# A change to a kernel

A Trainium2 kernel in raw Bass. Each change is traced through the code before it is run; then its result is given, and at the end why.

## The inputs

The reference program's inputs, by name, type and shape:

~~~text
x: float32 [4, 256, 128]
ctx_1024: float32 [4, 512, 128]
mask_BxS2_bk0: bool [4, 512]
mask_BxSxS2_bk1: bool [4, 256, 512]
L0_xattn_Wq: float32 [128, 128]
L0_xattn_bq: float32 [128]
L0_xattn_Wkv: float32 [256, 128]
L0_xattn_bkv: float32 [256]
L0_xattn_qn_w: float32 [8]
L0_xattn_qn_b: float32 [8]
L0_xattn_kn_w: float32 [8]
L0_xattn_kn_b: float32 [8]
L0_xattn_Wo: float32 [128, 128]
L0_xattn_bo: float32 [128]
L0_ffn_Wq: float32 [128, 128]
L0_ffn_bq: float32 [128]
L0_ffn_Wk: float32 [128, 128]
L0_ffn_bk: float32 [128]
L0_ffn_Wv: float32 [128, 128]
L0_ffn_bv: float32 [128]
L0_ffn_Wo: float32 [128, 128]
L0_ffn_bo: float32 [128]
L0_ffn_gW: float32 [128, 8]
L0_ffn_gb: float32 [8]
L0_ffn_W1: float32 [8, 128, 256]
L0_ffn_b1: float32 [8, 256]
L0_ffn_W2: float32 [8, 256, 128]
L0_ffn_b2: float32 [8, 128]
L0_ffn_ln1_g: float32 [128]
L0_ffn_ln1_b: float32 [128]
L0_ffn_ln2_g: float32 [128]
L0_ffn_ln2_b: float32 [128]
L1_xattn_Wq: float32 [128, 16, 8]
L1_xattn_bq: float32 [16, 8]
L1_xattn_Wk: float32 [128, 16, 8]
L1_xattn_bk: float32 [16, 8]
L1_xattn_Wv: float32 [128, 16, 8]
L1_xattn_bv: float32 [16, 8]
L1_xattn_Wo: float32 [16, 8, 128]
L1_xattn_bo: float32 [128]
L1_ffn_w_router: float32 [128, 8]
L1_ffn_b_router: float32 [8]
L1_ffn_w1: float32 [8, 128, 512]
L1_ffn_b1: float32 [8, 512]
L1_ffn_w2: float32 [8, 512, 128]
L1_ffn_b2: float32 [8, 128]
~~~

## The kernel

This version passes the check below. Parts that the changes do not touch are left out, as marked.

~~~python
import concourse.bass as bass
from concourse import mybir
from contextlib import ExitStack
F32 = mybir.dt.float32
BF16 = mybir.dt.bfloat16
U8 = mybir.dt.uint8
U32 = mybir.dt.uint32
ALU = mybir.AluOpType
ACT = mybir.ActivationFunctionType
AX = mybir.AxisListType
P = 128
B, SQ, SK, D = 4, 256, 512, 128
H, DH = 16, 8
TOK = B * SQ
NT = TOK // P
HU = 4
UPB = H // HU
UNITS = B * UPB
QT = SQ // P
E = 8
CH = 512
QPART = (0, 0, 0, 1, 1, 2)
KPART = (0, 1, 2, 0, 1, 0)
K_RUNS = ((0, 3), (3, 2), (5, 1))
ROW_MASK, ROW_MAX = 64, 96
KROWS = ROW_MAX + 1
VW = 32
MASKED = -(2.0 ** 99)
LOWEST = -3.0e38
ISQ = DH ** -0.5
class Phase:
    def __init__(self, name, nk, sem, qk_norm, mask):
        self.name, self.nk, self.qk_norm, self.mask = name, nk, qk_norm, mask
        self.kw = nk * P
        kc = B * self.kw // CH
        jobs = []
        for c in range(kc):
            jobs.append(("k", c))
            if c < TOK // CH:
                jobs.append(("q", c))
        self.jobs = jobs
        self.vt = B * nk
        s = lambda what: sem(f"{name}_{what}")
        self.w_loaded = s("w_loaded")
        self.proj_ready = s("proj_ready")
        self.u_ready = qk_norm and s("u_ready")
        self.cent_ready = qk_norm and s("cent_ready")
        self.sq_ready = qk_norm and s("sq_ready")
        self.var_ready = qk_norm and s("var_ready")
        self.sd_ready = qk_norm and s("sd_ready")
        self.full_ready = s("full_ready")
        self.hi_ready = s("hi_ready")
        self.rest_ready = s("rest_ready")
        self.mid_ready = s("mid_ready")
        self.parts_ready = s("parts_ready")
        self.kept = [s(f"kept{r}") for r in range(2)]
        self.placed = s("placed")
        self.maskrow_placed = mask != "full" and s("maskrow_placed")
        self.v_ps = s("v_ps")
        self.v_ready = s("v_ready")
        self.v_masked = mask == "key" and s("v_masked")
        self.vcur_ready = s("vcur_ready")
        self.max_ps = s("max_ps")
        self.max_done = s("max_done")
        self.max_row = s("max_row")
        self.max_placed = [s(f"max_placed{r}") for r in range(2)]
        self.st_ps = s("st_ps")
        self.exp_done = s("exp_done")
        self.pv_done = s("pv_done")
        self.o_ready = s("o_ready")
        self.ot_ps = s("ot_ps")
        self.rd_ready = s("rd_ready")
        self.norm_done = s("norm_done")
        self.att_ps = s("att_ps")
        self.att_ready = s("att_ready")
        self.out_ps = s("out_ps")
        self.out_done = s("out_done")
def batches(a, j):
    kind, c = a.jobs[j]
    w = a.kw if kind == "k" else SQ
    return range(c * CH // w, (c + 1) * CH // w), w
def kept_total(a, j):
    return sum(16 * len(batches(a, i)[0]) for i in range(j % 2, j + 1, 2))
def placed_total(a):
    return sum(16 * len(batches(a, j)[0]) * len(K_RUNS if a.jobs[j][0] == "k" else QPART)
               for j in range(len(a.jobs)))
class NormSemaphores:
    def __init__(self, sem):
        self.var_ready = sem("norm_var_ready")
        self.sd_ready = sem("norm_sd_ready")
        self.done = sem("norm_done")
        self.t_ps = sem("norm_t_ps")
        self.t_ready = sem("norm_t_ready")
class Norm:
    def __init__(self, i, halves_before, tiles_before, shared):
        self.i, self.half0, self.tile0 = i, halves_before, tiles_before
        self.var_ready, self.sd_ready, self.done = shared.var_ready, shared.sd_ready, shared.done
        self.t_ps, self.t_ready = shared.t_ps, shared.t_ready
class GateSemaphores:
    def __init__(self, sem):
        self.logit_ps = sem("gate_logit_ps")
        self.shifted = sem("gate_shifted")
        self.gate_exp = sem("gate_exp")
        self.weight_ready = sem("gate_weight_ready")
        self.wt_ps = sem("gate_wt_ps")
        self.wt_ready = sem("gate_wt_ready")
        self.b2_ps = sem("gate_b2_ps")
        self.acc_ready = sem("gate_acc_ready")
class Moe:
    def __init__(self, i, ft, sem, gates, act, topk):
        self.i, self.ft, self.act, self.topk, self.gates = i, ft, act, topk, gates
        s = lambda what: sem(f"moe{i}_{what}")
        self.small_loaded = s("small_loaded")
        self.w_loaded = [s(f"w_loaded{r}") for r in range(2)]
        self.up_ps = s("up_ps")
        self.hid_ready = s("hid_ready")
        self.down_ps = s("down_ps")
        self.down_done = s("down_done")
def build(nc, I, out):
    ctx = ExitStack()
    with ctx:
        sb = lambda name, shape, dt=F32: ctx.enter_context(nc.sbuf_tensor(name, shape, dt))
        sem = lambda name: ctx.enter_context(nc.semaphore(name))
        PS = ctx.enter_context(nc.psum_tensor("PS", [P, 8, CH], F32))
        Kop = sb("Kop", [P, B * H, SK], BF16)
        Qop = sb("Qop", [P, B * H, SQ], BF16)
        Kself = Kop[:].rearrange("p a (c k) -> p (a c) k", k=SQ)[:, 0:B * H, :]
        scratch = sb("scratch", [P, 16 * CH])
        X = sb("X", [P, NT, D])
        XN = sb("XN", [P, NT, D])
        XB = sb("XB", [P, NT, D])
# ... lines 132 to 134 left out
        parts = sb("parts", [P, 2, 3, CH], BF16)
        Vall = sb("Vall", [P, B * H, 4, DH + 1])
        Vcur = sb("Vcur", [P, 2, 4, HU, VW])
        mqk = sb("mqk", [P, B * QT, SK], BF16)
        mkq = sb("mkq", [P, B * 2, 2 * SQ], BF16)
        osb = sb("osb", [P, 2, SQ])
        mst = sb("mst", [P, 2, 32], BF16)
        mtr = sb("mtr", [P, 2, 32], BF16)
        ident = sb("ident", [P, P])
        identb = sb("identb", [P, P], BF16)
# ... lines 145 to 165 left out
        W = {}
# ... lines 167 to 184 left out
        prob = scratch[:].rearrange("p (r c) -> p r c", r=2)
# ... lines 186 to 190 left out
        pool_rows = sem("pool_rows")
# ... lines 192 to 198 left out
        A = [Phase("ax", 4, sem, True, "key"), Phase("as", 2, sem, False, None),
# ... lines 200 to 203 left out
        N = [Norm(i, 2 * (i - (i > 3)), NT * i + (i > 2), norms) for i in range(6)]
        gate_sems = GateSemaphores(sem)
        M = [Moe(0, 2, sem, gate_sems, ACT.Relu, 2), Moe(1, 4, sem, gate_sems, ACT.Gelu, 1)]
        identb_ready = sem("identb_ready")
        mqk_ready = sem("mqk_ready")
        bcast = lambda ap, n: ap.partition_broadcast(n)
        kept_q = nc.dram_tensor("kept_q", (B, 3 * DH, H, SQ), BF16, kind="Internal").ap()
        kept_k = {nk: nc.dram_tensor(f"kept_k{nk}", (B, 3 * DH, H, nk * P), BF16, kind="Internal").ap()
# ... lines 212 to 214 left out
        def _(sp):
# ... lines 216 to 236 left out
            def place_parts(a):
                def place(j):
                    sp.wait_ge(a.kept[j % 2], kept_total(a, j))
                    k = a.jobs[j][0] == "k"
                    op = (Kop if a.nk == 4 else Kself) if k else Qop
                    back = (kept_k[a.nk] if k else kept_q)
                    for b in batches(a, j)[0]:
                        for first, n in (K_RUNS if k else [(t, 1) for t in range(len(QPART))]):
                            part = (KPART if k else QPART)[first]
                            sp.dma_start(op[first * DH:(first + n) * DH, b * H:(b + 1) * H, :],
                                         back[b, part * DH:(part + n) * DH, :, :]).then_inc(a.placed, 16)
                for j, (kind, c) in enumerate(a.jobs):
# ... lines 249 to 251 left out
                    for i, b in enumerate(bs):
                        sp.dma_start(back[b].rearrange("(s d) h t -> (d h) s t", s=3),
                                     parts[:, j % 2, :, i * w:(i + 1) * w]).then_inc(a.kept[j % 2], 16)
                    if j:
                        place(j - 1)
                place(len(a.jobs) - 1)
            def place_max(a, u, par, half):
                sp.wait_ge(a.max_row, u + 1)
                for g in range(4):
                    dst = Qop[ROW_MAX:ROW_MAX + 1, bass.ds(u * HU, HU), :].rearrange(
                        "o h (q g j) -> o (h q) g j", q=QT, g=4)[:, :, g, :]
                    sp.dma_start(dst, mtr[32 * g:32 * g + HU * QT, par, :]).then_inc(a.max_placed[par], 16)
            def attention(a):
                if a.mask == "key":
                    sp.wait_ge(maskrow_ready, 1)
                    for h in range(H):
                        sp.dma_start(
                            Kop[ROW_MASK:ROW_MASK + 1, :, :].rearrange("o (b h) k -> o b h k", h=H)[:, :, h, :],
                            maskrow.rearrange("o (b k) -> o b k", b=B)).then_inc(a.maskrow_placed, 16)
                place_parts(a)
                place_max(a, 0, 0, 0)
                place_max(a, 1, 1, 0)
                with sp.Fori(1, UNITS // 2) as k:
                    place_max(a, 2 * k, 0, k)
                    place_max(a, 2 * k + 1, 1, k)
            def experts(i, m):
                def load(e, slot, name):
                    w = m.ft * P
                    sp.dma_start(w1s[:, slot, 0:w + m.ft], I[f"w1{i}"][bass.ds(e, 1), :, :].rearrange("e p f -> p (e f)")).then_inc(m.w_loaded[slot], 16)
                    sp.dma_start(w2s[:, slot, 0:w], I[f"w2{i}"][bass.ds(e, 1), :, :].rearrange("e p f -> p (e f)")).then_inc(m.w_loaded[slot], 16)
                load(0, 0, "")
                load(1, 1, "")
                with sp.Fori(1, E // 2) as k:
                    sp.wait_ge(m.down_ps, (2 * k - 1) * NT)
                    load(2 * k, 0, "")
                    sp.wait_ge(m.down_ps, 2 * k * NT)
                    load(2 * k + 1, 1, "")
            attention(A[0])
            sp.wait_ge(A[0].pv_done, UNITS)
            sp.dma_start(mkq_raw, I["mask1_kq"]).then_inc(masks_loaded, 16)
            sp.wait_ge(zerorow_ready, 1)
            for h in range(H):
                sp.dma_start(
                    Kop[ROW_MASK:ROW_MASK + 1, :, :].rearrange("o (b h) k -> o b h k", h=H)[:, :, h, :],
                    zrow.rearrange("o (b k) -> o b k", b=B)).then_inc(A[1].maskrow_placed, 16)
            attention(A[1])
            sp.wait_ge(A[1].pv_done, UNITS)
            experts(0, M[0])
            sp.wait_ge(M[0].down_ps, E * NT)
            attention(A[2])
            sp.wait_ge(A[2].pv_done, UNITS)
            experts(1, M[1])
            sp.wait_ge(M[1].down_done, E * NT)
            sp.dma_start(out.rearrange("(t p) d -> p t d", p=P), XB[:]).then_inc(stored, 16)
            sp.wait_ge(stored, 16)
        @block.gpsimd
        def _(pool):
            nc.gpsimd.memset(Qop[32:64, :, :].bitcast(F32), 0.0).then_inc(pool_rows, 1)
            pool.wait_ge(pool_rows, 1)
            nc.gpsimd.memset(Qop[64:96, :, :], 1.0).then_inc(pool_rows, 1)
            pool.wait_ge(pool_rows, 2)
            nc.gpsimd.memset(Kop[96:128, 0:32, :], -1.0).then_inc(pool_rows, 1)
            pool.wait_ge(pool_rows, 3)
            nc.gpsimd.memset(Vcur[:], 0.0)
            nc.gpsimd.memset(mst[:], 0.0)
            nc.gpsimd.memset(eps6[:], 1e-6)
            nc.gpsimd.memset(zrow, 0.0).then_inc(zerorow_ready, 1)
            for e in range(E):
                nc.gpsimd.memset(iota[:, e:e + 1], float(e))
            nc.gpsimd.memset(Vall[:], 1.0).then_inc(pool_const, 1)
            pool.wait_ge(masks_loaded, 16 * 3)
            nc.gpsimd.tensor_scalar(mqk[:], mraw, MASKED, None,
                                    ALU.mult).then_inc(mqk_ready, 1)
            def stage(a, u, par, first=False):
                if not first:
                    pool.wait_ge(a.pv_done, u - 1)
                src = Vall[:, bass.ds(u * HU, HU), 0:a.nk, :].rearrange("p h k d -> p k h d")
                last = nc.gpsimd.tensor_copy(Vcur[:, par, 0:a.nk, :, 0:DH + 1], src)
                last.then_inc(a.vcur_ready, 1)
            for a in A:
                if a.mask == "key":
                    pool.wait_ge(a.v_ready, a.vt)
                    pool.wait_ge(dve_const, 1)
                    for t in range(a.vt):
                        b, k = divmod(t, a.nk)
                        v = Vall[:, b * H:(b + 1) * H, k, :]
                        nc.gpsimd.tensor_scalar(v, v, keep[:, t:t + 1], None, ALU.mult).then_inc(a.v_masked, 1)
                    pool.wait_ge(a.v_masked, a.vt)
                else:
                    pool.wait_ge(a.v_ready, a.vt)
                stage(a, 0, 0, True)
                stage(a, 1, 1, True)
                with pool.Fori(1, UNITS // 2) as k:
                    stage(a, 2 * k, 0)
                    stage(a, 2 * k + 1, 1)
                if a.mask == "key":
                    pool.wait_ge(a.vcur_ready, UNITS)
                    nc.gpsimd.memset(Vall[:], 1.0).then_inc(pool_const, 1)
        @block.scalar
        def _(act):
            def norm_sd(n):
                act.wait_ge(n.var_ready, n.i + 1)
                nc.scalar.activation(sd[:], veps[:], ACT.Sqrt).then_inc(n.sd_ready, 1)
            def norm_transposed(n):
                for half in range(2):
                    act.wait_ge(n.t_ps, n.half0 + half + 1)
                    nc.scalar.copy(xT[:, half * CH:(half + 1) * CH], PS[:, 6 + half, :]).then_inc(n.t_ready, 1)
            def prepare(a):
                nj = len(a.jobs)
                if a.qk_norm:
                    act.wait_ge(pool_const, 1)
                    for j in range(nj):
                        act.wait_ge(a.cent_ready, j + 1)
                        nc.scalar.copy(cbuf[:, j, :], PS[:, j, :])
                        nc.scalar.activation(ubuf[:, j, :], PS[:, j, :], ACT.Square).then_inc(a.sq_ready, 1)
                    for j in range(nj):
                        act.wait_ge(a.var_ready, j + 1)
                        nc.scalar.activation(ubuf[:, j, :], PS[:, j, :], ACT.Sqrt, bias=eps6[:]).then_inc(a.sd_ready, 1)
                for j in range(nj):
                    r = j % 2
                    act.wait_ge(a.full_ready, j + 1)
                    if j >= 2:
                        act.wait_ge(a.kept[r], kept_total(a, j - 2))
                    nc.scalar.copy(parts[:, r, 0, :], ubuf[:, j, :]).then_inc(a.hi_ready, 1)
                    act.wait_ge(a.rest_ready, j + 1)
                    nc.scalar.copy(parts[:, r, 1, :], rbuf[:, r, :]).then_inc(a.mid_ready, 1)
            def exps(a, u, par, first=False):
                if not first:
                    act.wait_ge(a.pv_done, u - 1)
                for i in range(a.nk):
                    act.wait_ge(a.st_ps, u * a.nk + i + 1)
                    bank = 2 + 2 * (i % 2)
                    nc.scalar.activation(prob[:, par, i * 2 * CH:(i + 1) * 2 * CH],
                                         PS[:, bank:bank + 2, :], ACT.Exp).then_inc(a.exp_done, 1)
            def evacuate(a, u, par, first=False):
                act.wait_ge(a.pv_done, u + 1)
                if not first:
                    act.wait_ge(a.ot_ps, u - 1)
                nc.scalar.copy(osb[:, par, :], PS[:, 6, 0:SQ]).then_inc(a.o_ready, 1)
            def attention(i, a):
                exps(a, 0, 0, True)
                exps(a, 1, 1, True)
                evacuate(a, 0, 0, True)
                exps(a, 2, 0)
                evacuate(a, 1, 1, True)
                with act.Fori(1, UNITS // 2 - 1) as k:
                    exps(a, 2 * k + 1, 1)
                    evacuate(a, 2 * k, 0)
                    exps(a, 2 * k + 2, 0)
                    evacuate(a, 2 * k + 1, 1)
                exps(a, UNITS - 1, 1)
                evacuate(a, UNITS - 2, 0)
                evacuate(a, UNITS - 1, 1)
                for half in range(2):
                    act.wait_ge(a.att_ps, half + 1)
                    nc.scalar.mul(xT[:, half * CH:(half + 1) * CH], PS[:, half, :],
                                  ISQ if i == 2 else 1.0).then_inc(a.att_ready, 1)
            def gates(m):
                act.wait_ge(m.gates.shifted, m.i + 1)
                nc.scalar.activation(gl[1][:], gl[0][:], ACT.Exp).then_inc(m.gates.gate_exp, 1)
                act.wait_ge(m.gates.wt_ps, m.i + 1)
                nc.scalar.copy(wT[:].rearrange("e (a c) -> e a c", a=2), PS[0:E, 1:3, :]).then_inc(m.gates.wt_ready, 1)
            def experts(i, m):
                def hidden(e, j, n0):
                    c = j % 2
                    if n0 is not None:
                        act.wait_ge(m.down_ps, n0)
                    for f in range(m.ft):
                        act.wait_ge(m.up_ps, (e * 2 + c) * m.ft + f + 1)
                        bank = (j * m.ft + f) % 4
                        nc.scalar.activation(hid[:, c, f, :], PS[:, bank, :], m.act,
                                             bias=w1s[:, j // 2, m.ft * P + f:m.ft * P + f + 1]).then_inc(m.hid_ready, 1)
# ... lines 424 to 454 left out
        def _(dve):
            steps = [0]
            def link(ins):
                steps[0] += 1
                ins.then_inc(dve_step, 1)
                dve.wait_ge(dve_step, steps[0])
            def count(ins):
                steps[0] += 1
                ins.then_inc(dve_step, 1)
            def sync():
                dve.wait_ge(dve_step, steps[0])
            V = nc.vector
            def over_tiles(t):
                return t[:].unsqueeze(1).to_broadcast([P, NT, D])
# ... lines 469 to 504 left out
            def split(a, j):
                r = j % 2
                dve.wait_ge(a.hi_ready, j + 1)
                V.tensor_tensor(rbuf[:, r, :], ubuf[:, j, :], parts[:, r, 0, :],
                                ALU.subtract).then_inc(a.rest_ready, 1)
                dve.wait_ge(a.mid_ready, j + 1)
                V.tensor_tensor(parts[:, r, 2, :], rbuf[:, r, :], parts[:, r, 1, :],
                                ALU.subtract).then_inc(a.parts_ready, 1)
            def values(i, a):
                if i == 0:
                    dve.wait_ge(pool_const, 1)
                if i == 1:
                    dve.wait_ge(pool_const, 2)
                for t in range(a.vt):
                    b, k = divmod(t, a.nk)
                    if t % 4 == 0:
                        dve.wait_ge(a.v_ps, t // 4 + 1)
                    V.tensor_tensor(Vall[:, b * H:(b + 1) * H, k, 0:DH],
                                    PS[:, 6 + t // 4 % 2, t % 4 * D:(t % 4 + 1) * D].rearrange("p (h d) -> p h d", d=DH),
                                    W[f"bv{i}"][:].rearrange("p (h d) -> p h d", d=DH), ALU.add).then_inc(a.v_ready, 1)
            def maxima(a, u, par, first=False):
                if not first:
                    dve.wait_ge(a.max_row, u - 1)
                for s in range(2 * a.nk):
                    dve.wait_ge(a.max_ps, u * 2 * a.nk + s + 1)
                    if a.nk == 4:
                        V.tensor_reduce(mst[:, par, s:s + 1], PS[:, s % 2, :], AX.X, ALU.max).then_inc(a.max_done, 1)
                    else:
                        hp, q = divmod(s, 2)
                        V.tensor_reduce(mst[:, par, 4 * hp + q:4 * hp + q + 3:2],
                                        PS[:, s % 2, :].rearrange("p (h k) -> p h k", h=2), AX.X,
                                        ALU.max).then_inc(a.max_done, 1)
                dve.wait_ge(a.max_done, (u + 1) * 2 * a.nk)
                if not first:
                    dve.wait_ge(a.max_placed[par], (u - par) * 32)
                V.transpose(mtr[:, par, :], mst[:, par, :]).then_inc(a.max_row, 1)
            def normalise(a, u, par, first=False):
                dve.wait_ge(a.ot_ps, u + 1)
                o = PS[:, 7, :].rearrange("p (r q h c) -> p r q h c", r=2, q=QT, h=HU)[:, 0]
                rd = rden[:, par, :].rearrange("p (q h) -> p q h", q=QT)
                V.reciprocal(rd, o[:, :, :, DH]).then_inc(a.rd_ready, 1)
                dve.wait_ge(a.rd_ready, u + 1)
                dst = att[:, bass.ds(u // UPB, 1), :, bass.ds(u % UPB * HU * DH, HU * DH)].rearrange(
                    "p b q (h d) -> p (b q) h d", h=HU)
                V.tensor_tensor(dst, o[:, :, :, 0:DH],
                                rd.unsqueeze(3).to_broadcast([P, QT, HU, DH]), ALU.mult).then_inc(a.norm_done, 1)
            def attention(i, a):
                maxima(a, 0, 0, True)
                maxima(a, 1, 1, True)
                maxima(a, 2, 0)
                maxima(a, 3, 1)
                maxima(a, 4, 0)
                if i == 0:
                    dve.wait_ge(mqk_ready, 1)
                normalise(a, 0, 0)
                with dve.Fori(1, UNITS // 2 - 2) as k:
                    maxima(a, 2 * k + 3, 1)
                    normalise(a, 2 * k - 1, 1)
                    maxima(a, 2 * k + 4, 0)
                    normalise(a, 2 * k, 0)
                maxima(a, UNITS - 1, 1)
                for u in range(UNITS - 5, UNITS):
                    normalise(a, u, u % 2)
            def project_out(i, a, res, dst):
                for t in range(NT):
                    dve.wait_ge(a.out_ps, t // 4 + 1)
                    V.tensor_tensor(dst[:, t, :], PS[:, 2 + t // 4, t % 4 * D:(t % 4 + 1) * D], res[:, t, :],
                                    ALU.add).then_inc(a.out_done, 1)
                dve.wait_ge(a.out_done, NT)
            def gates(i, m, res):
# ... lines 575 to 604 left out
                V.tensor_tensor(XB[:], PS[:, 3:5, :].rearrange("p a (t d) -> p (a t) d", d=D), res[:],
                                ALU.add).then_inc(m.gates.acc_ready, 1)
                dve.wait_ge(m.gates.acc_ready, m.i + 1)
            def experts(i, m):
                def add(e, first=False):
                    for t in range(NT):
                        n = e * NT + t
                        dve.wait_ge(m.down_ps, n + 1)
                        if not first:
                            dve.wait_ge(m.down_done, n + 1 - NT)
                        V.scalar_tensor_tensor(XB[:, t, :], PS[:, 4 + t % 4, 0:D],
                                               gw_[:, t, bass.ds(e, 1)], XB[:, t, :],
                                               ALU.mult, ALU.add).then_inc(m.down_done, 1)
                add(0, True)
                with dve.Fori(1, E) as e:
                    add(e)
                dve.wait_ge(m.down_done, E * NT)
            dve.wait_ge(masks_loaded, 16 * 3)
            V.memset(Kop[32:64, :, :].bitcast(F32), 0.0)
            V.memset(Kop[64:96, :, :].bitcast(F32), 0.0)
            V.memset(Kop[96:128, 32:64, :], -1.0)
            V.tensor_copy(keep[:], keepraw[:]).then_inc(dve_const, 1)
            link(V.tensor_copy(maskrow, maskrow_raw))
            V.tensor_scalar(maskrow, maskrow, 1.0, -MASKED, ALU.subtract, ALU.mult).then_inc(maskrow_ready, 1)
# ... lines 629 to 668 left out
        def _(pe):
            mm = nc.tensor.matmul
            def norm_transpose(n, extra=0):
                pe.wait_ge(const_loaded, 16 * 8)
                for half in range(2):
                    pe.wait_ge(n.done, n.tile0 + 4 * half + 4)
                    if extra:
                        pe.wait_ge(n.done, n.tile0 + NT + extra)
                    for t in range(4 * half, 4 * half + 4):
                        last = nc.tensor.transpose(PS[:, 6 + half, t % 4 * P:(t % 4 + 1) * P], XN[:, t, :], ident[:])
                    last.then_inc(n.t_ps, 1)
            def prepare(i, a, n):
                pe.wait_ge(a.w_loaded, 16 * 8)
                pe.wait_ge(ctx_loaded, 16)
                for j, (kind, c) in enumerate(a.jobs):
                    src = xT if kind == "q" else a.src
                    if j == 0 or src is xT:
                        pe.wait_ge(n.t_ready, n.half0 + 2)
                    mm(PS[:, j, :], W[f"{kind}{i}"][:], src[:, c * CH:(c + 1) * CH], start=True, stop=True).then_inc(a.proj_ready, 1)
                if a.qk_norm:
                    for j in range(len(a.jobs)):
                        pe.wait_ge(a.u_ready, j + 1)
                        mm(PS[:, j, :], cmat[:], ubuf[:, j, :], start=True, stop=True).then_inc(a.cent_ready, 1)
                    for j in range(len(a.jobs)):
                        pe.wait_ge(a.sq_ready, j + 1)
                        mm(PS[:, j, :], gmat[:], ubuf[:, j, :], start=True, stop=True).then_inc(a.var_ready, 1)
                for t in range(a.vt):
                    if t % 4 == 0 and t >= 8:
                        pe.wait_ge(a.v_ready, t - 4)
                    last = mm(PS[:, 6 + t // 4 % 2, t % 4 * D:(t % 4 + 1) * D], a.src[:, t * P:(t + 1) * P],
                              W[f"v{i}"][:], start=True, stop=True)
                    if t % 4 == 3:
                        last.then_inc(a.v_ps, 1)
            def max_slot(a, u, s, par, first=False):
                n = u * 2 * a.nk + s
                if not (first and s < 2):
                    pe.wait_ge(a.max_done, n - 1)
                if a.nk == 4:
                    h, q = divmod(s, 2)
                    full = a.mask == "full"
                    if full:
                        mm(PS[:, s % 2, :], identb[:], mqk[:, bass.ds(u // UPB * QT + q, 1), :].rearrange("p o k -> p (o k)"),
                           start=True, stop=False)
                    last = mm(PS[:, s % 2, :], Qop[0:ROW_MAX, bass.ds(u * HU + h, 1), q * P:(q + 1) * P].rearrange("p o q -> p (o q)"),
                              Kop[0:ROW_MAX, bass.ds(u * HU + h, 1), :].rearrange("p o k -> p (o k)"), start=not full, stop=True)
                else:
                    hp, q = divmod(s, 2)
                    for i in range(2):
                        h = 2 * hp + i
                        last = mm(PS[:, s % 2, i * SQ:(i + 1) * SQ],
                                  Qop[0:ROW_MAX, bass.ds(u * HU + h, 1), q * P:(q + 1) * P].rearrange("p o q -> p (o q)"),
                                  Kself[0:ROW_MAX, bass.ds(u * HU + h, 1), :].rearrange("p o k -> p (o k)"), start=True, stop=True)
                last.then_inc(a.max_ps, 1)
            def score_slot(a, u, s, par, first=False):
                n = u * a.nk + s
                if not (first and s < 2):
                    pe.wait_ge(a.exp_done, n - 1)
                for half in range(2):
                    bank = 2 + 2 * (s % 2) + half
                    if a.mask == "full":
                        mm(PS[:, bank, :], identb[:], mkq[:, bass.ds(u // UPB * 2 + half, 1), :].rearrange("p o k -> p (o k)"),
                           start=True, stop=False, skip_group_check=True)
                    for kk in range(2):
                        if a.nk == 4:
                            h, kt, K = s, 2 * half + kk, Kop
                        else:
                            h, kt, K = 2 * s + half, kk, Kself
                        last = mm(PS[:, bank, kk * SQ:(kk + 1) * SQ],
                                  K[0:KROWS, bass.ds(u * HU + h, 1), kt * P:(kt + 1) * P].rearrange("p o k -> p (o k)"),
                                  Qop[0:KROWS, bass.ds(u * HU + h, 1), :].rearrange("p o q -> p (o q)"),
                                  start=a.mask != "full", stop=True, skip_group_check=True)
                last.then_inc(a.st_ps, 1)
            def value_tile(a, u, par, kt):
                for h in range(HU):
                    last = mm(PS[32 * h:32 * h + 32, 6, 0:SQ], Vcur[:, par, kt, h, :],
                              prob[:, par, (h * a.nk + kt) * SQ:(h * a.nk + kt + 1) * SQ],
                              start=kt == 0, stop=kt == a.nk - 1)
                if kt == a.nk - 1:
                    last.then_inc(a.pv_done, 1)
            def to_tokens(a, u, par, first=False):
                pe.wait_ge(a.o_ready, u + 1)
                if not first:
                    pe.wait_ge(a.norm_done, u)
                for q in range(QT):
                    last = nc.tensor.transpose(PS[:, 7, q * P:(q + 1) * P], osb[:, par, q * P:(q + 1) * P], ident[:])
                last.then_inc(a.ot_ps, 1)
            def step(a, u, par, half, maxes=True, scores=True, values=True, tokens=True, first=False, ftok=False):
                if scores:
                    pe.wait_ge(a.max_placed[par], half * 64 + 64)
                if tokens:
                    to_tokens(a, u - 2, par, ftok)
                for i in range(a.nk):
                    if maxes:
                        max_slot(a, u + 2, 2 * i, par)
                        max_slot(a, u + 2, 2 * i + 1, par)
                    if scores:
                        score_slot(a, u, i, par, first)
                    if values:
                        if i == 0:
                            pe.wait_ge(a.exp_done, u * a.nk)
                            pe.wait_ge(a.vcur_ready, u)
                            if not first_values(u):
                                pe.wait_ge(a.o_ready, u - 1)
                        value_tile(a, u - 1, 1 - par, i)
            def first_values(u):
                return isinstance(u, int) and u == 1
            def attention(i, a):
                pe.wait_ge(a.placed, placed_total(a))
                if i < 2:
                    pe.wait_ge(a.maskrow_placed, 16 * H)
                pe.wait_ge(a.v_ready, a.vt)
                if i == 1:
                    pe.wait_ge(mkq_ready, 1)
                if a.mask == "full":
                    pe.wait_ge(mqk_ready, 1)
                for u in range(2):
                    for s in range(2 * a.nk):
                        max_slot(a, u, s, u % 2, first=u == 0)
                step(a, 0, 0, 0, values=False, tokens=False, first=True)
                step(a, 1, 1, 0, tokens=False)
                step(a, 2, 0, 1, ftok=True)
                with pe.Fori(1, UNITS // 2 - 2) as k:
                    step(a, 2 * k + 1, 1, k)
                    step(a, 2 * k + 2, 0, k + 1)
                step(a, UNITS - 3, 1, UNITS // 2 - 2)
                step(a, UNITS - 2, 0, UNITS // 2 - 1, maxes=False)
                step(a, UNITS - 1, 1, UNITS // 2 - 1, maxes=False)
                step(a, UNITS, 0, 0, maxes=False, scores=False)
                to_tokens(a, UNITS - 1, 1)
                pe.wait_ge(a.norm_done, UNITS)
                for half in range(2):
                    for t in range(4 * half, 4 * half + 4):
                        last = nc.tensor.transpose(PS[:, half, t % 4 * P:(t % 4 + 1) * P], att[:, t // QT, t % QT, :], ident[:])
                    last.then_inc(a.att_ps, 1)
                for t in range(NT):
                    if t % 4 == 0:
                        pe.wait_ge(a.att_ready, t // 4 + 1)
                    last = mm(PS[:, 2 + t // 4, t % 4 * D:(t % 4 + 1) * D], xT[:, t * P:(t + 1) * P], W[f"o{i}"][:],
                       start=True, stop=True)
                    if t % 4 == 3:
                        last.then_inc(a.out_ps, 1)
# ... lines 810 to 825 left out
                def up(e, j, first=False):
                    c = j % 2
                    if c == 0:
                        pe.wait_ge(m.w_loaded[j // 2], (e - j // 2) * 16 + 32)
                    for f in range(m.ft):
                        n = (e * 2 + c) * m.ft + f
                        if not (first and c * m.ft + f < 4):
                            pe.wait_ge(m.hid_ready, n - 3)
                        mm(PS[:, (j * m.ft + f) % 4, :], w1s[:, j // 2, f * P:(f + 1) * P],
                           xT[:, c * CH:(c + 1) * CH], start=True, stop=True).then_inc(m.up_ps, 1)
                def down(e, j, first=False):
                    c = j % 2
                    pe.wait_ge(m.hid_ready, (e * 2 + c + 1) * m.ft)
                    for t in range(4):
                        n = e * NT + 4 * c + t
                        if not (first and c == 0):
                            pe.wait_ge(m.down_done, n - 3)
                        for f in range(m.ft):
                            last = mm(PS[:, 4 + t, 0:D], hid[:, c, f, t * P:(t + 1) * P],
                                      w2s[:, j // 2, f * D:(f + 1) * D], start=f == 0, stop=f == m.ft - 1)
                        last.then_inc(m.down_ps, 1)
# ... lines 847 to 879 left out
def kernel(**inputs):
# ... lines 881 to 884 left out
    rows = lambda a: np.ascontiguousarray(a)
# ... lines 886 to 894 left out
    def up(w, b, ft):
        return rows(np.concatenate([w, b.reshape(E, ft, P).transpose(0, 2, 1)], 2))
    def down(w, ft):
        return rows(w.reshape(E, ft, P, D).transpose(0, 2, 1, 3).reshape(E, P, ft * D))
    a = {
# ... lines 900 to 902 left out
        "mask0_col": rows(m0.reshape(B * SK // P, P).T),
        "mask1_qk": rows(m1.reshape(B * QT, P, SK).transpose(1, 0, 2)),
        "mask1_kq": rows(m1.reshape(B, SQ, SK // P, P).transpose(3, 0, 2, 1).reshape(P, B * 2, 2 * SQ)),
        "ident": np.eye(P, dtype=np.float32), "cmat": centre, "gmat": mean,
        "lnw": rows(np.stack([heads(g[x0 + n]) for n in ("qn_w", "qn_b", "kn_w", "kn_b")], 1)),
        "wq0": by_dim(g[x0 + "Wq"].T), "wk0": by_dim(Wkv[:D].T), "wv0": rows(Wkv[D:].T), "wo0": rows(g[x0 + "Wo"].T),
        "bq0": col(by_dim(g[x0 + "bq"])), "bk0": col(by_dim(bkv[:D])), "bv0": rows(bkv[D:]), "bo0": g[x0 + "bo"],
# ... lines 910 to 917 left out
        "gateW1": g[f1 + "w_router"], "gateB1": g[f1 + "b_router"], "b21": g[f1 + "b2"],
        "w11": up(g[f1 + "w1"], g[f1 + "b1"], 4), "w21": down(g[f1 + "w2"], 4),
    }
    nc = bacc.Bacc("TRN2", target_bir_lowering=False, num_devices=1, dynamic_dma_scratch_size=4096)
    aps = {n: nc.dram_tensor("in_" + n, v.shape, mybir.dt.from_np(v.dtype), kind="ExternalInput").ap()
           for n, v in a.items()}
    out = nc.dram_tensor("out", (TOK, D), F32, kind="ExternalOutput").ap()
# ... lines 925 to 928 left out
~~~

## The check

Each version is built for the chip and then run in the instruction-level simulator with its race detector on. The run must end, and the outputs must be finite and agree with the reference within bounds. A version can fail by a data race, a semaphore race, a deadlock, NaN or inf, wrong values, a read of memory that it has not written, or a refusal by the build. The simulator fills memory that was never written with NaN and refuses most reads of bytes that still belong to an earlier tile.

## Change 1, to the kernel above

~~~diff
--- before.py
+++ after.py
@@ -27,6 +27,7 @@
 VW = 32
 MASKED = -(2.0 ** 99)
 LOWEST = -3.0e38
+ONES_PAIR = 1.0019378662109375
 ISQ = DH ** -0.5
 class Phase:
     def __init__(self, name, nk, sem, qk_norm, mask):
@@ -60,8 +61,11 @@
         self.v_ready = s("v_ready")
         self.v_masked = mask == "key" and s("v_masked")
         self.vcur_ready = s("vcur_ready")
+        self.mcur_ready = mask == "full" and s("mcur_ready")
         self.max_ps = s("max_ps")
         self.max_done = s("max_done")
+        self.max_half = mask == "full" and s("max_half")
+        self.max_col = mask == "full" and s("max_col")
         self.max_row = s("max_row")
         self.max_placed = [s(f"max_placed{r}") for r in range(2)]
         self.st_ps = s("st_ps")
@@ -138,6 +142,9 @@
         mqk = sb("mqk", [P, B * QT, SK], BF16)
         mkq = sb("mkq", [P, B * 2, 2 * SQ], BF16)
         osb = sb("osb", [P, 2, SQ])
+        mcur = sb("mcur", [P, 2, QT, SK], BF16)
+        junk = parts[:].rearrange("p r s c -> p (r s) c")
+        mstf = sb("mstf", [P, 2, 32])
         mst = sb("mst", [P, 2, 32], BF16)
         mtr = sb("mtr", [P, 2, 32], BF16)
         ident = sb("ident", [P, P])
@@ -263,6 +270,10 @@
                     sp.dma_start(dst, mtr[32 * g:32 * g + HU * QT, par, :]).then_inc(a.max_placed[par], 16)
             def attention(a):
                 if a.mask == "key":
+                    sp.wait_ge(pool_rows, B + 1)
+                    for half in range(2):
+                        sp.dma_start(Kop[ROW_MAX:ROW_MAX + 1, half * 32:(half + 1) * 32, :].rearrange("o a k -> o (a k)").bitcast(F32),
+                                     I["minus_ones"]).then_inc(a.maskrow_placed, 16)
                     sp.wait_ge(maskrow_ready, 1)
                     for h in range(H):
                         sp.dma_start(
@@ -306,12 +317,9 @@
             sp.wait_ge(stored, 16)
         @block.gpsimd
         def _(pool):
-            nc.gpsimd.memset(Qop[32:64, :, :].bitcast(F32), 0.0).then_inc(pool_rows, 1)
-            pool.wait_ge(pool_rows, 1)
-            nc.gpsimd.memset(Qop[64:96, :, :], 1.0).then_inc(pool_rows, 1)
-            pool.wait_ge(pool_rows, 2)
-            nc.gpsimd.memset(Kop[96:128, 0:32, :], -1.0).then_inc(pool_rows, 1)
-            pool.wait_ge(pool_rows, 3)
+            for b in range(B):
+                nc.gpsimd.memset(Kop[:, b * H:(b + 1) * H, :].bitcast(F32), 0.0).then_inc(pool_rows, 1)
+            nc.gpsimd.memset(Qop[:].bitcast(F32), ONES_PAIR).then_inc(pool_rows, 1)
             nc.gpsimd.memset(Vcur[:], 0.0)
             nc.gpsimd.memset(mst[:], 0.0)
             nc.gpsimd.memset(eps6[:], 1e-6)
@@ -328,6 +336,11 @@
                 src = Vall[:, bass.ds(u * HU, HU), 0:a.nk, :].rearrange("p h k d -> p k h d")
                 last = nc.gpsimd.tensor_copy(Vcur[:, par, 0:a.nk, :, 0:DH + 1], src)
                 last.then_inc(a.vcur_ready, 1)
+            def stage_mask(a, u, par, first=False):
+                if a.mask == "full":
+                    if not first:
+                        pool.wait_ge(a.max_row, u - 1)
+                    nc.gpsimd.tensor_copy(mcur[:, par, :, :], mqk[:, bass.ds(u // UPB * QT, QT), :]).then_inc(a.mcur_ready, 1)
             for a in A:
                 if a.mask == "key":
                     pool.wait_ge(a.v_ready, a.vt)
@@ -339,11 +352,19 @@
                     pool.wait_ge(a.v_masked, a.vt)
                 else:
                     pool.wait_ge(a.v_ready, a.vt)
+                stage_mask(a, 0, 0, True)
+                stage_mask(a, 1, 1, True)
                 stage(a, 0, 0, True)
                 stage(a, 1, 1, True)
-                with pool.Fori(1, UNITS // 2) as k:
+                stage_mask(a, 2, 0)
+                stage_mask(a, 3, 1)
+                with pool.Fori(1, UNITS // 2 - 1) as k:
                     stage(a, 2 * k, 0)
+                    stage_mask(a, 2 * k + 2, 0)
                     stage(a, 2 * k + 1, 1)
+                    stage_mask(a, 2 * k + 3, 1)
+                stage(a, UNITS - 2, 0)
+                stage(a, UNITS - 1, 1)
                 if a.mask == "key":
                     pool.wait_ge(a.vcur_ready, UNITS)
                     nc.gpsimd.memset(Vall[:], 1.0).then_inc(pool_const, 1)
@@ -378,11 +399,10 @@
             def exps(a, u, par, first=False):
                 if not first:
                     act.wait_ge(a.pv_done, u - 1)
-                for i in range(a.nk):
-                    act.wait_ge(a.st_ps, u * a.nk + i + 1)
-                    bank = 2 + 2 * (i % 2)
-                    nc.scalar.activation(prob[:, par, i * 2 * CH:(i + 1) * 2 * CH],
-                                         PS[:, bank:bank + 2, :], ACT.Exp).then_inc(a.exp_done, 1)
+                for s in range(2 * a.nk):
+                    act.wait_ge(a.st_ps, u * 2 * a.nk + s + 1)
+                    nc.scalar.activation(prob[:, par, s * CH:(s + 1) * CH], PS[:, 4 + s % 2, :],
+                                         ACT.Exp).then_inc(a.exp_done, 1)
             def evacuate(a, u, par, first=False):
                 act.wait_ge(a.pv_done, u + 1)
                 if not first:
@@ -525,16 +545,29 @@
             def maxima(a, u, par, first=False):
                 if not first:
                     dve.wait_ge(a.max_row, u - 1)
-                for s in range(2 * a.nk):
-                    dve.wait_ge(a.max_ps, u * 2 * a.nk + s + 1)
-                    if a.nk == 4:
-                        V.tensor_reduce(mst[:, par, s:s + 1], PS[:, s % 2, :], AX.X, ALU.max).then_inc(a.max_done, 1)
-                    else:
-                        hp, q = divmod(s, 2)
-                        V.tensor_reduce(mst[:, par, 4 * hp + q:4 * hp + q + 3:2],
-                                        PS[:, s % 2, :].rearrange("p (h k) -> p h k", h=2), AX.X,
-                                        ALU.max).then_inc(a.max_done, 1)
-                dve.wait_ge(a.max_done, (u + 1) * 2 * a.nk)
+                if a.mask == "full":
+                    dve.wait_ge(a.mcur_ready, u + 1)
+                    for s in range(2 * a.nk):
+                        dve.wait_ge(a.max_ps, u * 2 * a.nk + s + 1)
+                        dve.wait_ge(mqk_ready, 1)
+                        V.tensor_tensor_reduce(out=junk[:, s % 4, :], in0=PS[:, s % 4, :], in1=mcur[:, par, s % 2, :],
+                                               scale=1.0, scalar=LOWEST, op0=ALU.add, op1=ALU.max,
+                                               accum_out=mstf[:, par, s:s + 1]).then_inc(
+                                                   a.max_done if s % 2 else a.max_half, 1)
+                    dve.wait_ge(a.max_done, (u + 1) * a.nk)
+                    V.tensor_copy(mst[:, par, 0:2 * a.nk], mstf[:, par, 0:2 * a.nk]).then_inc(a.max_col, 1)
+                    dve.wait_ge(a.max_col, u + 1)
+                else:
+                    for p in range(a.nk):
+                        dve.wait_ge(a.max_ps, u * 2 * a.nk + 2 * p + 2)
+                        banks = PS[:, p % 2 * 2:p % 2 * 2 + 2, :]
+                        if a.nk == 4:
+                            V.tensor_reduce(mst[:, par, 2 * p:2 * p + 2], banks, AX.X, ALU.max).then_inc(a.max_done, 1)
+                        else:
+                            V.tensor_reduce(mst[:, par, 4 * p:4 * p + 4].rearrange("p (i q) -> p q i", q=2),
+                                            banks.rearrange("p q (i k) -> p q i k", i=2), AX.X,
+                                            ALU.max).then_inc(a.max_done, 1)
+                    dve.wait_ge(a.max_done, (u + 1) * a.nk)
                 if not first:
                     dve.wait_ge(a.max_placed[par], (u - par) * 32)
                 V.transpose(mtr[:, par, :], mst[:, par, :]).then_inc(a.max_row, 1)
@@ -620,9 +653,6 @@
                     add(e)
                 dve.wait_ge(m.down_done, E * NT)
             dve.wait_ge(masks_loaded, 16 * 3)
-            V.memset(Kop[32:64, :, :].bitcast(F32), 0.0)
-            V.memset(Kop[64:96, :, :].bitcast(F32), 0.0)
-            V.memset(Kop[96:128, 32:64, :], -1.0)
             V.tensor_copy(keep[:], keepraw[:]).then_inc(dve_const, 1)
             link(V.tensor_copy(maskrow, maskrow_raw))
             V.tensor_scalar(maskrow, maskrow, 1.0, -MASKED, ALU.subtract, ALU.mult).then_inc(maskrow_ready, 1)
@@ -699,44 +729,36 @@
                               W[f"v{i}"][:], start=True, stop=True)
                     if t % 4 == 3:
                         last.then_inc(a.v_ps, 1)
-            def max_slot(a, u, s, par, first=False):
+            def max_slot(a, u, s, first=False):
+                n = u * 2 * a.nk + s
+                if s % 2 == 0 and not (first and s < 4):
+                    pe.wait_ge(a.max_done, n // 2 - 1)
+                bank = s % 4
+                hp, q = divmod(s, 2)
+                if a.nk == 4:
+                    last = mm(PS[:, bank, :], unit_head(Qop, u, hp, ROW_MAX, q * P, P),
+                              unit_head(Kop, u, hp, ROW_MAX, 0, SK), start=True, stop=True)
+                else:
+                    for i in range(2):
+                        last = mm(PS[:, bank, i * SQ:(i + 1) * SQ], unit_head(Qop, u, 2 * hp + i, ROW_MAX, q * P, P),
+                                  unit_head(Kself, u, 2 * hp + i, ROW_MAX, 0, SQ), start=True, stop=True)
+                last.then_inc(a.max_ps, 1)
+            def unit_head(op, u, h, rows, first, n):
+                return op[0:rows, bass.ds(u * HU + h, 1), first:first + n].rearrange("p o c -> p (o c)")
+            def score_slot(a, u, s, first=False):
                 n = u * 2 * a.nk + s
                 if not (first and s < 2):
-                    pe.wait_ge(a.max_done, n - 1)
-                if a.nk == 4:
-                    h, q = divmod(s, 2)
-                    full = a.mask == "full"
-                    if full:
-                        mm(PS[:, s % 2, :], identb[:], mqk[:, bass.ds(u // UPB * QT + q, 1), :].rearrange("p o k -> p (o k)"),
-                           start=True, stop=False)
-                    last = mm(PS[:, s % 2, :], Qop[0:ROW_MAX, bass.ds(u * HU + h, 1), q * P:(q + 1) * P].rearrange("p o q -> p (o q)"),
-                              Kop[0:ROW_MAX, bass.ds(u * HU + h, 1), :].rearrange("p o k -> p (o k)"), start=not full, stop=True)
-                else:
-                    hp, q = divmod(s, 2)
-                    for i in range(2):
-                        h = 2 * hp + i
-                        last = mm(PS[:, s % 2, i * SQ:(i + 1) * SQ],
-                                  Qop[0:ROW_MAX, bass.ds(u * HU + h, 1), q * P:(q + 1) * P].rearrange("p o q -> p (o q)"),
-                                  Kself[0:ROW_MAX, bass.ds(u * HU + h, 1), :].rearrange("p o k -> p (o k)"), start=True, stop=True)
-                last.then_inc(a.max_ps, 1)
-            def score_slot(a, u, s, par, first=False):
-                n = u * a.nk + s
-                if not (first and s < 2):
                     pe.wait_ge(a.exp_done, n - 1)
-                for half in range(2):
-                    bank = 2 + 2 * (s % 2) + half
-                    if a.mask == "full":
-                        mm(PS[:, bank, :], identb[:], mkq[:, bass.ds(u // UPB * 2 + half, 1), :].rearrange("p o k -> p (o k)"),
-                           start=True, stop=False, skip_group_check=True)
-                    for kk in range(2):
-                        if a.nk == 4:
-                            h, kt, K = s, 2 * half + kk, Kop
-                        else:
-                            h, kt, K = 2 * s + half, kk, Kself
-                        last = mm(PS[:, bank, kk * SQ:(kk + 1) * SQ],
-                                  K[0:KROWS, bass.ds(u * HU + h, 1), kt * P:(kt + 1) * P].rearrange("p o k -> p (o k)"),
-                                  Qop[0:KROWS, bass.ds(u * HU + h, 1), :].rearrange("p o q -> p (o q)"),
-                                  start=a.mask != "full", stop=True, skip_group_check=True)
+                bank = 4 + s % 2
+                h, kt0 = divmod(2 * s, a.nk)
+                K = Kop if a.nk == 4 else Kself
+                if a.mask == "full":
+                    mm(PS[:, bank, :], identb[:], mkq[:, bass.ds(u // UPB * 2 + s % 2, 1), :].rearrange("p o k -> p (o k)"),
+                       start=True, stop=False, skip_group_check=True)
+                for kk in range(2):
+                    last = mm(PS[:, bank, kk * SQ:(kk + 1) * SQ],
+                              unit_head(K, u, h, KROWS, (kt0 + kk) * P, P), unit_head(Qop, u, h, KROWS, 0, SQ),
+                              start=a.mask != "full", stop=True, skip_group_check=True)
                 last.then_inc(a.st_ps, 1)
             def value_tile(a, u, par, kt):
                 for h in range(HU):
@@ -758,14 +780,14 @@
                 if tokens:
                     to_tokens(a, u - 2, par, ftok)
                 for i in range(a.nk):
-                    if maxes:
-                        max_slot(a, u + 2, 2 * i, par)
-                        max_slot(a, u + 2, 2 * i + 1, par)
-                    if scores:
-                        score_slot(a, u, i, par, first)
+                    for s in (2 * i, 2 * i + 1):
+                        if maxes:
+                            max_slot(a, u + 2, s)
+                        if scores:
+                            score_slot(a, u, s, first)
                     if values:
                         if i == 0:
-                            pe.wait_ge(a.exp_done, u * a.nk)
+                            pe.wait_ge(a.exp_done, u * 2 * a.nk)
                             pe.wait_ge(a.vcur_ready, u)
                             if not first_values(u):
                                 pe.wait_ge(a.o_ready, u - 1)
@@ -775,15 +797,13 @@
             def attention(i, a):
                 pe.wait_ge(a.placed, placed_total(a))
                 if i < 2:
-                    pe.wait_ge(a.maskrow_placed, 16 * H)
+                    pe.wait_ge(a.maskrow_placed, 16 * (H + 2 * (i == 0)))
                 pe.wait_ge(a.v_ready, a.vt)
                 if i == 1:
                     pe.wait_ge(mkq_ready, 1)
-                if a.mask == "full":
-                    pe.wait_ge(mqk_ready, 1)
                 for u in range(2):
                     for s in range(2 * a.nk):
-                        max_slot(a, u, s, u % 2, first=u == 0)
+                        max_slot(a, u, s, first=u == 0)
                 step(a, 0, 0, 0, values=False, tokens=False, first=True)
                 step(a, 1, 1, 0, tokens=False)
                 step(a, 2, 0, 1, ftok=True)
@@ -903,6 +923,7 @@
         "mask0_col": rows(m0.reshape(B * SK // P, P).T),
         "mask1_qk": rows(m1.reshape(B * QT, P, SK).transpose(1, 0, 2)),
         "mask1_kq": rows(m1.reshape(B, SQ, SK // P, P).transpose(3, 0, 2, 1).reshape(P, B * 2, 2 * SQ)),
+        "minus_ones": np.full((1, B * H * SK // 4), -ONES_PAIR, np.float32),
         "ident": np.eye(P, dtype=np.float32), "cmat": centre, "gmat": mean,
         "lnw": rows(np.stack([heads(g[x0 + n]) for n in ("qn_w", "qn_b", "kn_w", "kn_b")], 1)),
         "wq0": by_dim(g[x0 + "Wq"].T), "wk0": by_dim(Wkv[:D].T), "wv0": rows(Wkv[D:].T), "wo0": rows(g[x0 + "Wo"].T),
@@ -918,7 +939,7 @@
         "gateW1": g[f1 + "w_router"], "gateB1": g[f1 + "b_router"], "b21": g[f1 + "b2"],
         "w11": up(g[f1 + "w1"], g[f1 + "b1"], 4), "w21": down(g[f1 + "w2"], 4),
     }
-    nc = bacc.Bacc("TRN2", target_bir_lowering=False, num_devices=1, dynamic_dma_scratch_size=4096)
+    nc = bacc.Bacc("TRN2", target_bir_lowering=False, num_devices=1, dynamic_dma_scratch_size=1024)
     aps = {n: nc.dram_tensor("in_" + n, v.shape, mybir.dt.from_np(v.dtype), kind="ExternalInput").ap()
            for n, v in a.items()}
     out = nc.dram_tensor("out", (TOK, D), F32, kind="ExternalOutput").ap()
~~~

### Trace

1. Hunks in order.
   - Constants: `ONES_PAIR = 1.0019378662109375`.
   - Phase: `mcur_ready`, `max_half`, `max_col`, for the full mask only.
   - Buffers: `mcur` (4096 bytes per partition), `mstf` (256 bytes), `junk` as a view of `parts`.
   - sp `attention`: for the key phase, wait `pool_rows >= B + 1`, then two DMAs of `minus_ones` into row 96 of Kop.
   - Pool start: four fp32-view memsets of all of Kop to 0, one of all of Qop to `ONES_PAIR`; the old row memsets go.
   - Pool: `stage_mask` copies two q tiles of mqk into `mcur`, interleaved with `stage`.
   - Scalar `exps`: one bank per slot, banks 4 and 5, `2 * a.nk` slots.
   - DVE `maxima`: full phase uses `tensor_tensor_reduce`; other phases reduce two banks at once from 0-3.
   - DVE start: three Kop memsets removed.
   - PE: maxima in banks 0-3, scores in banks 4-5, waits renumbered; `maskrow_placed` target grows by 32 for i == 0; the PE wait on `mqk_ready` goes.
   - Host: input `minus_ones` filled with `-ONES_PAIR`; DMA scratch 4096 to 1024.

2. SBUF space. The visible growth is 4352 bytes per partition, and a scratch parameter falls by 3072. The full allocation list is partly left out, so the total cannot be formed. Nothing printed shows an overflow.

3. Who initialises Kop and Qop before the first DMA into them? Pool increments `pool_rows` five times: four Kop pieces and Qop. sp waits for `B + 1` = 5 before `minus_ones`, the mask row and `place_parts`. The removed DVE memsets covered rows 32-127, which lie inside the new `Kop[:, ...]` range. Rows 48-63 of Qop are now 1 rather than 0, but those rows of Kop are 0. Every used row has a writer, and that order closes on the value 5.

4. Is `ONES_PAIR` two bf16 ones? The fraction 0.0019378662109375 times 2^23 is 16256 = 0x3F80. The fp32 word is 0x3F803F80, so both halves are 0x3F80 = 1.0. The Qop memset gives ones, as the mask row needs.

5. Is `-ONES_PAIR` two bf16 minus ones? Negating an fp32 flips only bit 31. The word is 0xBF803F80. Its high half is 0xBF80 = -1.0, but its low half is still 0x3F80 = +1.0. A pair of minus ones would be 0xBF80BF80, whose fraction is 0xBF80/2^23, about 0.005844. Thus the DMA stores alternating +1.0 and -1.0 in row 96.
   Shape check: each half is 32 * 512 = 16384 bf16 elements, or 8192 fp32 words; the source is `B * H * SK // 4` = 8192 words. All of row 96 is filled this way, the +1.0 at even key indices.

6. Does that row reach a result? `KROWS = ROW_MAX + 1` = 97, and `score_slot` uses `unit_head(K, u, h, KROWS, ...)`, so row 96 is contracted. `place_max` stores the maximum m of each query in row 96 of Qop. An odd key yields s - m and an even key s + m. No later DMA or memset printed restores row 96 of Kop; the mask DMAs write row 64, and `place_parts` writes rows 0-47. Kself is a view of Kop, with even column positions still +1.
   The softmax weight of even keys is multiplied by exp(2m) relative to odd ones. The denominator comes from the ones column of Vall with the same weights, so it does not cancel the factor. With m near 2 the factor is about 55. The values of odd keys nearly vanish.

7. Does it become inf or NaN instead? In the cross phase the normalised queries and keys have DH = 8, so with ordinary norm weights m is only a few units and exp(2m) is finite. In the full phase a masked key has about -6e29 and its exponential is 0. Where m is moderate, every sum is finite. Overflow needs s + m above about 88, which nothing printed suggests.

8. Max-bank recycling. For s = 4 in unit 0, n = 4 and PE waits `max_done >= 1`, the pair in banks 0-1. For s = 6 it waits for 2, banks 2-3. For unit 1, s = 0, nk = 4: n = 8, wait 3, while pair 2 used banks 0-1. In the full phase `max_done` comes only from odd slots; the even one precedes it on VectorE, which the Trainium skill (PSUM) calls strict FIFO. The last unit has n/2 - 1 of the same form. No bank is overwritten early.

9. Scores and exponentials. Slot s uses bank 4 + s % 2, and PE waits `exp_done >= n - 1` for n = 2, which is slot 0's completion. `divmod(2 * s, a.nk)` gives h = 1, kt0 = 2 for s = 3, nk = 4; prob offset 3 * 512 equals (1 * 4 + 2) * 256. For nk = 2, s = 3 gives h = 3 and offset 1536 = 6 * 256. Values wait for `u * 2 * a.nk`. Banks 6 and 7 stay with values and tokens. These indices agree.

10. `mcur` staging and deadlock. `stage_mask(2)` waits `max_row >= 1`, so unit 0 has finished with half 0. In trip k = 1 unit 4 is staged after `stage(2)`, which waits `pv_done >= 1`, met in PE step 1; maxima of unit 4 run in step 2. In trip k = 6 units 14 and 15 are staged; PE reaches them in steps 12 and 13, after `pv_done` 11 and 12 become possible. Two `stage` calls finish the row at unit 15. No cycle appears.

11. `tensor_tensor_reduce` takes one PSUM input and one SBUF input, within the one-PSUM-input limit, and writes to SBUF. `mcur_ready` orders its mask. Its `junk` overlays `parts`, whose DMAs ended before `placed` let PE raise `max_ps`. The bf16 copy follows `max_done`, whose last increment is slot 7; slot 6 precedes it in the queue. `transpose` waits `max_col >= u + 1`. Pool's own `mqk` read follows its `mqk_ready` write by several waits on later work. A same-engine concern here is weaker than the certain fault of step 5.

12. Weighing. Synchronisation and bank counts close on the printed lines. The bit pattern in `minus_ones` is wrong on every schedule: +1.0 for half of the keys, uncorrected in all three attention phases. The forecast is a run that ends with finite outputs that disagree with the reference, because even keys are weighted by exp(2m) too much. Hidden allocations and the detector's view of same-engine order are lesser risks.

Verdict before the run: it gives wrong values (chance of passing: 5 in 100).

### Result

The version produced NaN or inf.

~~~text
NonfiniteError: dt.float32@PS_set+2560:[[4096, 128], [1, 512]]_acted has 1 nonfinite elements, 0.00152587890625%
~~~

## Why change 1 failed

Another version passed the same check. Against the failing version:

~~~diff
--- before.py
+++ after.py
@@ -28,6 +28,7 @@
 MASKED = -(2.0 ** 99)
 LOWEST = -3.0e38
 ONES_PAIR = 1.0019378662109375
+MINUS_ONES_PAIR = -1.0058441162109375
 ISQ = DH ** -0.5
 class Phase:
     def __init__(self, name, nk, sem, qk_norm, mask):
@@ -145,6 +146,7 @@
         mcur = sb("mcur", [P, 2, QT, SK], BF16)
         junk = parts[:].rearrange("p r s c -> p (r s) c")
         mstf = sb("mstf", [P, 2, 32])
+        gate = sb("gate", [P, 2, 4])
         mst = sb("mst", [P, 2, 32], BF16)
         mtr = sb("mtr", [P, 2, 32], BF16)
         ident = sb("ident", [P, P])
@@ -547,9 +549,11 @@
                     dve.wait_ge(a.max_row, u - 1)
                 if a.mask == "full":
                     dve.wait_ge(a.mcur_ready, u + 1)
+                    dve.wait_ge(mqk_ready, 1)
                     for s in range(2 * a.nk):
-                        dve.wait_ge(a.max_ps, u * 2 * a.nk + s + 1)
-                        dve.wait_ge(mqk_ready, 1)
+                        if s % 2 == 0:
+                            dve.wait_ge(a.max_ps, u * 2 * a.nk + s + 2)
+                            V.memset(gate[:, par, s // 2:s // 2 + 1], 0.0)
                         V.tensor_tensor_reduce(out=junk[:, s % 4, :], in0=PS[:, s % 4, :], in1=mcur[:, par, s % 2, :],
                                                scale=1.0, scalar=LOWEST, op0=ALU.add, op1=ALU.max,
                                                accum_out=mstf[:, par, s:s + 1]).then_inc(
@@ -732,7 +736,7 @@
             def max_slot(a, u, s, first=False):
                 n = u * 2 * a.nk + s
                 if s % 2 == 0 and not (first and s < 4):
-                    pe.wait_ge(a.max_done, n // 2 - 1)
+                    pe.wait_ge(a.max_done, u * a.nk + s // 2 - 1)
                 bank = s % 4
                 hp, q = divmod(s, 2)
                 if a.nk == 4:
@@ -923,7 +927,7 @@
         "mask0_col": rows(m0.reshape(B * SK // P, P).T),
         "mask1_qk": rows(m1.reshape(B * QT, P, SK).transpose(1, 0, 2)),
         "mask1_kq": rows(m1.reshape(B, SQ, SK // P, P).transpose(3, 0, 2, 1).reshape(P, B * 2, 2 * SQ)),
-        "minus_ones": np.full((1, B * H * SK // 4), -ONES_PAIR, np.float32),
+        "minus_ones": np.full((1, B * H * SK // 4), MINUS_ONES_PAIR, np.float32),
         "ident": np.eye(P, dtype=np.float32), "cmat": centre, "gmat": mean,
         "lnw": rows(np.stack([heads(g[x0 + n]) for n in ("qn_w", "qn_b", "kn_w", "kn_b")], 1)),
         "wq0": by_dim(g[x0 + "Wq"].T), "wk0": by_dim(Wkv[:D].T), "wv0": rows(Wkv[D:].T), "wo0": rows(g[x0 + "Wo"].T),
~~~

Both names hold fp32 words meant to be read as two bf16 values. `ONES_PAIR` is 0x3F803F80. Writing `-ONES_PAIR` flips only bit 31, giving 0xBF803F80: +1.0 in the low half (even keys) and -1.0 in the high half. The DMA of `minus_ones` puts these into row 96 of Kop, which `score_slot` contracts (`KROWS` = 97) with the query's maximum m. Odd keys get s - m, even keys s + m.

The message names offset 2560 = 5 * 512, bank 5, over 128 * 512 = 65536 elements; 0.00152587890625% is one element. That bank is read by `PS[:, 4 + s % 2, :]` with `ACT.Exp`. The cross phase's `prepare` also reads it, at j = 5, but the change leaves those lines alone. So the likely event is one s + m above about 88.7, where fp32 exp overflows. The message names neither phase nor unit.

The repair's `MINUS_ONES_PAIR` = -1.0058441162109375 is 0xBF80BF80, used in `np.full`. It cures the values. The `gate` memset, the moved waits and `u * a.nk + s // 2 - 1` (equal to `n // 2 - 1`) do not touch this fault.

The rule is bit arithmetic from the code. A chip would be harmed too: the same words give even keys the wrong weight, whether or not one overflows.

The trace in hindsight. Step 5 found the cause; step 7 chose the wrong symptom. It said "In the cross phase the normalised queries and keys have DH = 8, so with ordinary norm weights m is only a few units", then closed all phases with "Overflow needs s + m above about 88, which nothing printed suggests". No bound on m had been derived. The printed `Phase("as", 2, sem, False, None)` sets `qk_norm` to False, so the argument does not cover that phase. At s = m, overflow needs only m above about 44 in one of many scores, and the removed subtraction was the only guard for exp. The printed lines show that the guard is gone; they do not give the size of m, so neither finite outputs nor an overflow could be forecast firmly.

Step 11 left Pool's `mqk` read at "weaker": Pool's own wait for `v_masked` lies between its `mqk` write and that read. For slot 6's `accum_out` it relied on queue order, since `max_half` is never waited on. Slot 7 runs between that write and the copy, and the Trainium skill (VectorE: DVE Perf Modes) reports that one intervening VectorE instruction removed the stale read it measured. The passing version keeps this order.

To carry over. When a bf16 row is filled through fp32 words, check both 16-bit halves, since negating the word changes one sign only. If the row cancels the maximum before an exp, expect overflow unless the size of the scores is bounded in every phase.
